# Vector-engine order of the next block's X low-half split within the main loop's group-0 step

A Trainium2 kernel in raw Bass, reviewed for correctness before it was run.

## The reference

~~~python
import numpy as np
import jax
import jax.numpy as jnp
def _softmax(x, axis=-1):
    return jax.nn.softmax(x, axis=axis)
def _gelu(x):
    return jax.nn.gelu(x, approximate=True)
def _silu(x):
    return jax.nn.silu(x)
def _sigmoid(x):
    return jax.nn.sigmoid(x)
def _layernorm(x, axis=-1, eps=1e-05):
    m = jnp.mean(x, axis=axis, keepdims=True)
    v = jnp.var(x, axis=axis, keepdims=True)
    return (x - m) / jnp.sqrt(v + eps)
def _scatter_add(tgt, idx, src, axis=0):
    return tgt.at[idx].add(src)
def _segment_sum(src, seg, n):
    return jax.ops.segment_sum(src, seg, n)
kernel_name = 'mk_cond_resid_d1_seqx_r4_2056f0'
def setup_inputs(seed: int=0):
    np.random.seed(seed)
    _w = jnp.asarray
    def _rec_inputs():
        import jax
        import jax.numpy as jnp
        _rk = jax.random.key(seed)
        x = -0.000125 + 0.9999 * jax.random.normal(jax.random.fold_in(_rk, 1), (32, 256, 256), jnp.float32)
        _lenS = 256 - jax.random.randint(jax.random.fold_in(_rk, 7), (32,), 0, max(1, 256 // 4) + 1, jnp.int32)
        _lenS2 = 256 - jax.random.randint(jax.random.fold_in(_rk, 8), (32,), 0, max(1, 256 // 4) + 1, jnp.int32)
        itok_B_0_15 = jax.random.randint(jax.random.fold_in(_rk, 11), (32,), 0, 16, jnp.int32)
        return (x, itok_B_0_15)
    x, itok_B_0_15 = _rec_inputs()
    def _L0_cond_setup():
        import jax, jax.numpy as jnp
        import numpy as np
        B, N, DIM = (32, 256, 256)
        HID = 1024
        PART = 64
        OUT = 256
        SHARED = OUT - PART
        E = 16
        key = jax.random.key(seed)
        ks = jax.random.split(key, 8)
        s = 0.02
        return {'x': jax.random.normal(ks[0], (B, N, DIM), dtype=jnp.float32), 'indices': jax.random.randint(ks[1], (B,), 0, E, dtype=jnp.int64), 'fc1_w': jax.random.normal(ks[2], (HID, DIM), dtype=jnp.float32) * s, 'fc1_b': jnp.zeros((HID,), dtype=jnp.float32), 'fc2_w': jax.random.normal(ks[3], (SHARED, HID), dtype=jnp.float32) * s, 'fc2_b': jnp.zeros((SHARED,), dtype=jnp.float32), 'experts_w': jax.random.normal(ks[4], (E, PART, HID), dtype=jnp.float32) * s, 'experts_b': jnp.zeros((E, PART), dtype=jnp.float32)}
    _L0_cond_all = _L0_cond_setup()
    _L0_cond_in = {k: v for k, v in _L0_cond_all.items() if k in ('fc1_w', 'fc1_b', 'fc2_w', 'fc2_b', 'experts_w', 'experts_b')}
    del _L0_cond_all
    return {'x': x, 'itok_B_0_15': itok_B_0_15, 'L0_cond_fc1_w': _L0_cond_in['fc1_w'], 'L0_cond_fc1_b': _L0_cond_in['fc1_b'], 'L0_cond_fc2_w': _L0_cond_in['fc2_w'], 'L0_cond_fc2_b': _L0_cond_in['fc2_b'], 'L0_cond_experts_w': _L0_cond_in['experts_w'], 'L0_cond_experts_b': _L0_cond_in['experts_b']}
def reference(x, itok_B_0_15, L0_cond_fc1_w, L0_cond_fc1_b, L0_cond_fc2_w, L0_cond_fc2_b, L0_cond_experts_w, L0_cond_experts_b):
    import jax
    import jax.numpy as jnp
    def _L0_cond_ref(x, indices, fc1_w, fc1_b, fc2_w, fc2_b, experts_w, experts_b):
        import jax, jax.numpy as jnp
        import numpy as np
        B, N, DIM = (32, 256, 256)
        HID = 1024
        PART = 64
        OUT = 256
        SHARED = OUT - PART
        E = 16
        h = jax.nn.gelu(jnp.einsum('bnd,hd->bnh', x, fc1_w) + fc1_b, approximate=False)
        shared = jnp.einsum('bnh,sh->bns', h, fc2_w) + fc2_b
        We = experts_w[indices]
        be = experts_b[indices]
        expert_x = jnp.einsum('bnh,bph->bnp', h, We) + be[:, None, :]
        return jnp.concatenate([shared, expert_x], axis=-1)
    x = x + _L0_cond_ref(x, itok_B_0_15, L0_cond_fc1_w, L0_cond_fc1_b, L0_cond_fc2_w, L0_cond_fc2_b, L0_cond_experts_w, L0_cond_experts_b)
    return x
_drawn_inputs = setup_inputs
def setup_inputs(seed=0):
    import zlib
    import numpy as np
    out = dict(_drawn_inputs(seed))
    spreads = {'L0_cond_fc1_b': (0.0, 0.1), 'L0_cond_fc2_b': (0.0, 0.1), 'L0_cond_experts_b': (0.0, 0.1)}
    factors = {}
    for name, (base, spread) in spreads.items():
        noise = np.random.default_rng([zlib.crc32(name.encode()), seed]).standard_normal(out[name].shape)
        drawn = base * np.exp(spread * noise) if base else spread * noise
        out[name] = jnp.asarray(drawn.astype(out[name].dtype))
    for name, factor in factors.items():
        out[name] = (out[name] * factor).astype(out[name].dtype)
    return out
~~~

## The kernel before

This version passed the check below.

Parts that the change does not touch are left out, as marked.

~~~python
from contextlib import ExitStack
import concourse.bass as bass
from concourse import mybir
FP32 = mybir.dt.float32
FP32R = mybir.dt.float32r
BF16 = mybir.dt.bfloat16
ALU = mybir.AluOpType
ACT = mybir.ActivationFunctionType
HI, LO = 0, 1
A, B = 0, 1
def cond_mlp_residual(nc, x, index, fc1_w, fc1_b, fc2_w, fc2_b, experts_w, experts_b, out):
    P = 128
    ROWS, SEQ, DIM = x.shape
    HID = fc1_w.shape[0]
    SHARED = fc2_w.shape[0]
    E, PART = experts_w.shape[0], experts_w.shape[1]
    OUT = SHARED + PART
    R = 2
    T = SEQ // P
    TILES = R * T
    TOK = TILES * P
    BLOCKS = ROWS // R
    D = DIM // P
    K = HID // P
    HALF = K // 2
    GROUPS = 2
    PLAIN = 2
    PAIRS = K // 2
    BANK = 512
    GELUS = 4
    SLOTS = 6
    WARM = 20
    W_A11, W_A12, W_A22, W_S1, W_S2, W_S3, W_S4, W_A21 = range(8)
    X_B11, X_B21, X_B22, X_T1, X_T2, X_T3, X_T4 = range(7)
    S_ORDER = (0, 1, 3, 2)
    BANK_A, BANK_B, BANK_C = (0, 1), 2, 3
    S = 32
    Q = P // S
    XJ = DIM // Q
    HJ = HID // Q
    PA = PART // S
    SA = SHARED // S
    M = TOK // S
# ... lines 44 to 50 left out
    with ctx:
        def sbuf(name, shape, dtype=FP32):
            return ctx.enter_context(nc.sbuf_tensor(name, shape, dtype))
        def psum(name, shape):
            return ctx.enter_context(nc.psum_tensor(name, shape, FP32))
        def sem(name):
            return ctx.enter_context(nc.semaphore(name))
# ... lines 58 to 181 left out
        LAST = BLOCKS - 1
        LAST_T = group(LAST, GROUPS - 1)
# ... lines 184 to 194 left out
        def _(sp):
# ... lines 196 to 257 left out
            for n in range(PLAIN, BLOCKS):
                if n + 3 <= LAST:
                    sp.wait_ge(x_sq, D * (n + 1))
                    load_x_pieces(n + 3)
                store(n - 2, 1)
                sp.wait_ge(stored[n % 2], 16 * R * (n // 2))
                load_x(n)
                if n + 1 <= LAST:
                    sp.wait_ge(e_sq, R * n)
                    numbers = load_experts(n + 1)
                    sp.wait_ge(resid_ready, 4 * n)
                    load_expert_bias(n + 1, numbers)
                store(n - 1, 0)
            store(LAST - 1, 1)
            store(LAST, 0)
            store(LAST, 1)
            for par in range(2):
                sp.wait_ge(stored[par], 16 * R * (BLOCKS // 2))
        @block.gpsimd
        def _(pool):
# ... lines 278 to 336 left out
            for n in range(PLAIN, BLOCKS):
                for g in range(GROUPS):
                    t = group(n, g)
                    if t > 0:
                        pair_lo(pair_at(t - 1, 0))
                        pair_lo(pair_at(t - 1, 1))
                    if g == 0 and n + 1 <= LAST:
                        x_sums_lo(n + 1)
                    if g == 1:
# ... lines 346 to 350 left out
        def _(act):
# ... lines 352 to 528 left out
            for n in range(PLAIN, BLOCKS):
                for g in range(GROUPS):
                    t = group(n, g)
                    if g == 1:
                        experts_high(n - 1, 1)
                    elif n + 1 <= LAST:
                        b_copy(n + 1)
                        x_high(n + 1)
# ... lines 537 to 542 left out
                    if t > 0:
                        lower_pair(t - 1)
                    if g == 0 and n + 1 <= LAST:
                        x_sums_high(n + 1)
            upper_pair(LAST_T)
            lower_pair(LAST_T)
            experts_high(LAST, 1)
        @block.vector
        def _(dve):
# ... lines 552 to 567 left out
            def s_square(s):
                dve.wait_ge(s_added, S_ORDER.index(s) + 1)
                nc.vector.transpose(
                    tr_ps[:, s_bank(s), :].rearrange("p (i q c) -> p i q c", i=HALF, c=S),
                    s_in[:, s].rearrange("p q i c -> p i q c")).then_inc(s_sq, 1)
            def s_low(s):
                dve.wait_ge(s_hi, S_ORDER.index(s) + 1)
                nc.vector.tensor_tensor(w1t[:, W_S1 + s, LO, :], tr_ps[:, s_bank(s), :],
                                        w1t[:, W_S1 + s, HI, :].bitcast(FP32), ALU.subtract)\
                    .then_inc(s_lo, 1)
            def w2_square(f):
                if f < 2:
                    dve.wait_ge(w2_loaded, 16 * Q)
                    dve.wait_ge(w1_lo, f + 1)
                else:
                    dve.wait_ge(w2_lo, f - 1)
                k = 2 * f
                nc.vector.transpose(
                    acc_ps[:, f % 2, 0:2 * SHARED].rearrange("p (k a c) -> p a k c", k=2, c=S),
                    w2_piece[:, :, k * S:(k + 2) * S].rearrange("p a (k c) -> p a k c", c=S))\
                    .then_inc(w2_sq, 1)
            def w2_low(f):
                dve.wait_ge(w2_hi, f + 1)
                k = 2 * f
                nc.vector.tensor_tensor(
                    w2t[:, LO, k:k + 2, PART:OUT],
                    acc_ps[:, f % 2, 0:2 * SHARED].rearrange("p (k c) -> p k c", k=2),
                    w2t[:, HI, k:k + 2, PART:OUT].bitcast(FP32), ALU.subtract)\
                    .then_inc(w2_lo, 1)
            def experts_square(n, b):
                par = n % 2
                if b == 0:
                    dve.wait_ge(e_loaded[par], 16 * R * Q * (n // 2 + 1))
                src = pieces[:, e_slot[par], :].rearrange("p (a j) -> p a j", j=HJ)
                nc.vector.transpose(
                    tr_ps[:, b, :].rearrange("p (k a c) -> p a k c", k=K, c=S),
                    src[:, PA * b:PA * (b + 1), :].rearrange("p a (k c) -> p a k c", c=S))\
                    .then_inc(e_sq, 1)
            def experts_low(n, b):
                dve.wait_ge(e_hi, R * n + b + 1)
                nc.vector.tensor_tensor(expert_columns(LO, b),
                                        tr_ps[:, b, :].rearrange("p (k c) -> p k c", k=K),
                                        expert_columns(HI, b).bitcast(FP32), ALU.subtract)\
                    .then_inc(e_lo, 1)
            def x_square(n, d):
                par = n % 2
                if d == 0:
                    dve.wait_ge(xp_loaded[par], 16 * Q * ((n + 1) // 2))
                src = pieces[:, x_slot[par], :].rearrange("p (m c d) -> p d m c", m=M, d=D)
                nc.vector.transpose(tr_ps[:, d, :].rearrange("p (m c) -> p m c", c=S),
                                    src[:, d, :, :]).then_inc(x_sq, 1)
            def x_sum(o, in0, in1):
                nc.vector.tensor_tensor(t_sum[:, o, :], in0, in1, ALU.subtract)\
                    .then_inc(t_added, 1)
            def plain_low(q):
                dve.wait_ge(h_hi, q + 1)
                nc.vector.tensor_tensor(
                    ht[:, q % SLOTS, LO, :, :].rearrange("p k t -> p (k t)"),
                    gelu[:, q % GELUS, :, :].rearrange("p k t -> p (k t)"),
                    ht[:, q % SLOTS, HI, :, :].rearrange("p k t -> p (k t)").bitcast(FP32),
                    ALU.subtract).then_inc(plain_lo, 1)
            def x1_low(d):
                dve.wait_ge(x1_hi, d + 1)
                nc.vector.tensor_tensor(xt_plain[1][:, d, LO, :], tr_ps[:, d, :],
                                        xt_plain[1][:, d, HI, :].bitcast(FP32), ALU.subtract)\
                    .then_inc(x1_lo, 1)
            def x_sums_first(n):
                if n > PLAIN:
                    dve.wait_ge(xt_lo, n - PLAIN)
                dve.wait_ge(b_copied, n - 1)
                x_sum(0, b_rows[:, SEQ:2 * SEQ], b_rows[:, 0:SEQ])
                dve.wait_ge(xb_hi, 2 * (n - 1))
                x_sum(2, tr_ps[:, 1, SEQ:2 * SEQ], b_rows[:, SEQ:2 * SEQ])
            def x_sums_last(n):
                dve.wait_ge(t_added, 4 * (n - PLAIN) + 1)
                x_sum(1, tr_ps[:, 1, SEQ:2 * SEQ], t_sum[:, 0, :])
                dve.wait_ge(t_added, 4 * (n - PLAIN) + 3)
                x_sum(3, tr_ps[:, 1, 0:SEQ], t_sum[:, 1, :])
            def x_low(n, d):
                dve.wait_ge(xb_hi, 2 * (n - PLAIN) + d + 1)
                if d == 0:
                    nc.vector.tensor_tensor(
                        xt[:, n % 2, X_B11, LO, :], b_rows[:, 0:SEQ],
                        xt[:, n % 2, X_B11, HI, :].bitcast(FP32), ALU.subtract)\
                        .then_inc(xb_lo, 1)
                else:
                    nc.vector.tensor_tensor(
                        xt[:, n % 2, X_B21:X_B22 + 1, LO, :],
                        tr_ps[:, 1, :].rearrange("p (h t) -> p h t", h=2),
                        xt[:, n % 2, X_B21:X_B22 + 1, HI, :].bitcast(FP32), ALU.subtract)\
                        .then_inc(xb_lo, 1)
            def add_c11(t):
                dve.wait_ge(s1_copied, t + 1)
                dve.wait_ge(p2_filled, t + 1)
                if t >= 1:
                    dve.wait_ge(up_gelu, 2 * t)
                nc.vector.tensor_tensor(upper[:, :, 0:SEQ], bank(BANK_C), s1, ALU.add)\
                    .then_inc(c11_added, 1)
            def add_v(t):
                dve.wait_ge(p6_filled, t + 1)
                dve.wait_ge(s5_copied, t + 1)
                if t >= 1:
                    dve.wait_ge(c12_added, t)
                nc.vector.tensor_tensor(v_sum, bank(BANK_A[t % 2]), s5, ALU.add)\
                    .then_inc(v_added, 1)
            def add_c12(t):
                dve.wait_ge(p3_filled, t + 1)
                dve.wait_ge(v_added, t + 1)
                nc.vector.tensor_tensor(upper[:, :, SEQ:2 * SEQ], bank(BANK_C), v_sum,
                                        ALU.add).then_inc(c12_added, 1)
            def add_c22(t):
                dve.wait_ge(p7_filled, t + 1)
                if t >= 1:
                    dve.wait_ge(c22_gelu, 2 * t)
                nc.vector.tensor_tensor(c22, bank(BANK_A[t % 2]), s5, ALU.add)\
                    .then_inc(c22_added, 1)
            def drain(n, b):
                dve.wait_ge(resid_ready, 4 * n + 2 * b + 2)
                for t in range(T):
                    if t == 0:
                        dve.wait_ge(tile_filled, R * n + b + 1)
                    else:
                        dve.wait_ge(fc2_done, fc2_end(n, b, PAIRS - 1))
                    dst = resid[:, n % 2, b * T + t, :]
                    for v in (HI, LO):
                        src = acc_ps[:, t, v * OUT:(v + 1) * OUT]
                        if v == LO:
                            dve.wait_ge(drained, drained_at(n, b, t) - additions(b))
                        if b == 0:
                            nc.vector.tensor_tensor(dst[:, 0:SHARED], src[:, PART:OUT],
                                                    dst[:, 0:SHARED], ALU.add)\
                                .then_inc(drained, 1)
                            nc.vector.tensor_tensor(dst[:, SHARED:OUT], src[:, 0:PART],
                                                    dst[:, SHARED:OUT], ALU.add)\
                                .then_inc(drained, 1)
                        else:
                            nc.vector.tensor_tensor(dst, src, dst, ALU.add).then_inc(drained, 1)
            for d in range(D):
                x0_low(d)
            for d in range(D):
                w1_low(0, d)
            dve.wait_ge(b1_tr, 1)
            nc.vector.tensor_copy(b1[:, :], fc1_ps[:, 3, 0:K]).then_inc(b1_ready, 1)
            for d in range(D):
                w1_low(1, d)
            w2_square(0)
            w2_square(1)
            w2_low(0)
            w2_square(2)
            w2_low(1)
            w2_square(3)
            w2_low(2)
            w2_low(3)
            dve.wait_ge(w1_lo, 2 * D)
            for b in range(R):
                experts_square(0, b)
            for b in range(R):
                experts_low(0, b)
            dve.wait_ge(e_lo, 2)
            for d in range(D):
                x_square(1, d)
            for d in range(D):
                x1_low(d)
            dve.wait_ge(x1_lo, D)
            for d in range(D):
                x_square(PLAIN, d)
            x_sums_first(PLAIN)
            x_low(PLAIN, 0)
            x_sums_last(PLAIN)
            x_low(PLAIN, 1)
            dve.wait_ge(xb_lo, 2)
            dve.wait_ge(t_added, 4)
            experts_square(1, 0)
            drain(0, 0)
            plain_low(4)
            s_square(0)
            experts_low(1, 0)
            s_low(0)
            dve.wait_ge(e_lo, 3)
            dve.wait_ge(s_lo, 1)
            s_square(1)
            s_square(3)
            plain_low(5)
            s_low(1)
            s_low(3)
            dve.wait_ge(s_lo, 3)
            s_square(2)
            s_low(2)
            plain_low(6)
            dve.wait_ge(s_lo, 4)
            for d in range(D):
                x_square(PLAIN + 1, d)
            plain_low(7)
            for n in range(PLAIN, BLOCKS):
                for g in range(GROUPS):
                    t = group(n, g)
                    if g == 0 and n + 1 <= LAST:
                        x_sums_first(n + 1)
                        x_low(n + 1, 0)
                        x_sums_last(n + 1)
                        x_low(n + 1, 1)
                    if g == 1:
                        experts_low(n - 1, 1)
                        if n + 1 <= LAST:
                            dve.wait_ge(xb_lo, 2 * n - 2)
                        else:
                            dve.wait_ge(e_lo, R * n)
                        experts_square(n, 0)
                    if g == 0:
                        drain(n - 2, 1)
                    else:
                        drain(n - 1, 0)
                    add_c11(t)
                    add_v(t)
                    if g == 1:
                        experts_low(n, 0)
                    add_c12(t)
                    if g == 0:
                        if n + 1 <= LAST:
                            dve.wait_ge(xb_lo, 2 * n - 2)
                            dve.wait_ge(t_added, 4 * (n - 1))
                        experts_square(n - 1, 1)
                        add_c22(t)
                    else:
                        if n + 2 <= LAST:
                            dve.wait_ge(e_lo, R * n + 1)
                            x_square(n + 2, 0)
                        add_c22(t)
                        if n + 2 <= LAST:
                            x_square(n + 2, 1)
            dve.wait_ge(e_lo, R * LAST)
            experts_square(LAST, 1)
            drain(LAST - 1, 1)
            experts_low(LAST, 1)
            drain(LAST, 0)
            drain(LAST, 1)
        @block.tensor
        def _(pe):
            def transposes(dst, tiles):
                for c, tile in enumerate(tiles):
                    last = nc.tensor.transpose(dst[:, c * P:(c + 1) * P], tile, ident[:, :])
                return last
            def warm(times):
                bits = ident[:, :].bitcast(BF16)
                for _ in range(times):
                    nc.tensor.matmul(fc1_ps[:, 2, 0:2 * P], bits[:, 0:P], bits,
                                     start=True, stop=True)
            def x0_banks(b):
                pe.wait_ge(x0_loaded[b], 16)
                for d in range(D):
                    last = transposes(tr_ps[:, d, b * SEQ:(b + 1) * SEQ],
                                      [feature_chunk(resid[:, 0, b * T + t, :], d)
                                       for t in range(T)])
                    if b == R - 1:
                        last.then_inc(x0_tr, 1)
            def w1_bank(half, d):
                transposes((acc_ps, tr_ps)[half][:, d, :], [
                    feature_chunk(w1_in[:, k, :], d)
                    for k in range(half * HALF, (half + 1) * HALF)]).then_inc(w1_tr, 1)
            def conv_operand(j, d, v):
                m = 2 * (j // 4) + j % 2
                slot = ((W_A11, W_A12), (W_A21, W_A22))[j // 2 % 2][d]
                return w1t[:, slot, v, m * P:(m + 1) * P]
            def conv_chunk(c):
                k = chunk_of(c // 2, c % 2)
                if c == 3:
                    pe.wait_ge(b1_ready, 1)
                if c >= 4:
                    pe.wait_ge(conv_gelu, c - 3)
                terms = [(d, w, v) for d in range(D) for w, v in ((HI, HI), (HI, LO), (LO, HI))]
                for at, (d, w, v) in enumerate(terms):
                    last = nc.tensor.matmul(fc1_ps[:, c % 4, :], conv_operand(k, d, w),
                                            xt_plain[c // K][:, d, v, :],
                                            start=(at == 0), stop=(at == len(terms) - 1))
                last.then_inc(conv_filled, 1)
            def first_chunk():
                def product(d, w, v):
                    return nc.tensor.matmul(fc1_ps[:, 0, :], conv_operand(0, d, w), xt0[:, d, v, :],
                                            start=(d == 0 and w == v), stop=(d == D - 1 and w == LO))
                for d in range(D):
                    pe.wait_ge(w1_hi, d + 1)
                    product(d, HI, HI)
                    pe.wait_ge(x0_lo, d + 1)
                    product(d, HI, LO)
                for d in range(D):
                    pe.wait_ge(w1_lo, d + 1)
                    last = product(d, LO, HI)
                last.then_inc(conv_filled, 1)
            def product(n, g, dst, w, o, fresh):
                for j in range(2):
                    ms = slice((2 * g + j) * P, (2 * g + j + 1) * P)
                    for at, (wv, xv) in enumerate(((HI, HI), (HI, LO), (LO, HI))):
                        last = nc.tensor.matmul(
                            fc1_ps[:, dst, j * SEQ:(j + 1) * SEQ], w1t[:, w, wv, ms],
                            xt[:, n % 2, o, xv, :], start=(fresh and j == 0 and at == 0),
                            stop=True, skip_group_check=True)
                return last
            def product4(t):
                n, g = t // 2 + PLAIN, t % 2
                pe.wait_ge(c22_added, t + 1)
                product(n, g, BANK_A[t % 2], W_A22, X_T4, False).then_inc(p4_filled, 1)
            def fc2(i, first, count):
                n, b, r = i // (R * PAIRS), i // PAIRS % R, i % PAIRS
                q = PAIRS * n + r
                for u in range(first, first + count):
                    j, t = u // T, u % T
                    k = chunk_of(q, j)
                    if u == 0:
                        wait_h_lo(pe, q)
                        if r == 0:
                            pe.wait_ge(e_lo, R * n + b + 1)
                        if i == 0:
                            pe.wait_ge(w2_lo, 4)
                    if r == 0 and j == 0 and i > 0:
                        pe.wait_ge(drained, drained_at(n - (1 - b), 1 - b, t))
                    ts = slice((b * T + t) * P, (b * T + t + 1) * P)
                    nc.tensor.matmul(acc_ps[:, t, :].rearrange("p (v o) -> p v o", v=2),
                                     ht[:, q % SLOTS, HI, j, ts], w2t[:, :, k, fc2_columns(b)],
                                     start=(k == 0), stop=True, skip_group_check=True)
                    last = nc.tensor.matmul(acc_ps[:, t, OUT:2 * OUT],
                                            ht[:, q % SLOTS, LO, j, ts],
                                            w2t[:, HI, k, fc2_columns(b)],
                                            start=False, stop=True, skip_group_check=True)
                    if u == 3:
                        last.then_inc(fc2_done, 1)
                    elif r == PAIRS - 1 and u == 2:
                        last.then_inc(tile_filled, 1)
            pe.wait_ge(ident_ready, 1)
            warm(WARM)
            for b in range(R):
                x0_banks(b)
            warm(WARM // 2)
            pe.wait_ge(w1_loaded[0], 16 * Q)
            for d in range(D):
                w1_bank(0, d)
            pe.wait_ge(b1_loaded, 16)
            nc.tensor.transpose(fc1_ps[:, 3, 0:K], b1_in[:, :], ident[0:K, 0:K]).then_inc(b1_tr, 1)
            first_chunk()
            pe.wait_ge(w1_loaded[1], 16 * Q)
            for d in range(D):
                pe.wait_ge(x0_lo, d + 1)
                w1_bank(1, d)
            conv_chunk(1)
            conv_chunk(2)
            conv_chunk(3)
            pe.wait_ge(w1_lo, 4)
            conv_chunk(4)
            conv_chunk(5)
            conv_chunk(6)
            conv_chunk(7)
            fc2(0, 0, 4)
            fc2(1, 0, 4)
            pe.wait_ge(x1_lo, D)
            conv_chunk(K)
            conv_chunk(K + 1)
            for at in range(4):
                fc2(2 + at, 0, 4)
                conv_chunk(K + 2 + at)
            conv_chunk(2 * K - 2)
            conv_chunk(2 * K - 1)
            for n in range(PLAIN, BLOCKS):
                for g in range(GROUPS):
                    t = group(n, g)
                    a = BANK_A[t % 2]
                    i = 6 + 4 * t
                    if t > 0:
                        product4(t - 1)
                    fc2(i, 0, 4)
                    if g == 0:
                        pe.wait_ge(xb_lo, 2 * (n - 1))
                    if t >= 2:
                        pe.wait_ge(c21_gelu, 2 * (t - 1))
                    else:
                        pe.wait_ge(conv_gelu, PLAIN * K - 3 + t)
                    product(n, g, a, W_A11, X_B11, True).then_inc(p1_filled, 1)
                    fc2(i + 1, 0, 4)
                    if t > 0:
                        pe.wait_ge(c12_added, t)
                    else:
                        pe.wait_ge(conv_gelu, PLAIN * K)
                    product(n, g, BANK_C, W_A12, X_B21, True).then_inc(p2_filled, 1)
                    if g == 0:
                        pe.wait_ge(xt_lo, n - 1)
                    if t > 0:
                        pe.wait_ge(s5_copied, t)
                    else:
                        pe.wait_ge(s_lo, 1)
                    product(n, g, BANK_B, W_S1, X_T1, True).then_inc(p5_filled, 1)
                    pe.wait_ge(s1_copied, t + 1)
                    if t == 0:
                        pe.wait_ge(s_lo, 2)
                    product(n, g, a, W_S2, X_T2, False).then_inc(p6_filled, 1)
                    fc2(i + 2, 0, 3)
                    pe.wait_ge(c11_added, t + 1)
                    if t == 0:
                        pe.wait_ge(s_lo, 3)
                    product(n, g, BANK_C, W_S4, X_B22, True).then_inc(p3_filled, 1)
                    fc2(i + 2, 3, 1)
                    fc2(i + 3, 0, 1)
                    pe.wait_ge(v_added, t + 1)
                    if t == 0:
                        pe.wait_ge(s_lo, 4)
                    product(n, g, a, W_S3, X_T3, False).then_inc(p7_filled, 1)
                    fc2(i + 3, 1, 3)
            product4(LAST_T)
            for i in range(6 + 4 * (LAST_T + 1), R * PAIRS * BLOCKS):
                fc2(i, 0, 4)
_INS = ["x", "itok_B_0_15", "L0_cond_fc1_w", "L0_cond_fc1_b", "L0_cond_fc2_w", "L0_cond_fc2_b",
        "L0_cond_experts_w", "L0_cond_experts_b"]
def kernel(**inputs):
    import numpy as np
    import concourse.bacc as bacc
    from concourse.bass_utils import run_bass_kernel_spmd
    nc = bacc.Bacc("TRN2", target_bir_lowering=False, num_devices=1)
    arrays, args = {}, []
    for name in _INS:
        a = np.ascontiguousarray(inputs[name])
        arrays[f"in_{name}"] = a
        args.append(nc.dram_tensor(f"in_{name}", a.shape, mybir.dt.from_np(a.dtype),
                                   kind="ExternalInput").ap())
    out = nc.dram_tensor("out", arrays["in_x"].shape, FP32, kind="ExternalOutput").ap()
# ... lines 989 to 992 left out
~~~

## The change

The change shortens the Vector engine's path to the additions that the TensorE waits for. In group 0 of each block, the second low-half subtraction for the next block, `x_low(n + 1, 1)`, moves from ahead of the drain to just after `add_v(t)`. `drain`, `add_c11` and `add_v` can then start earlier. The X operand is needed only when the TensorE begins block n+1, so the later position should still meet its consumer in time.

~~~diff
--- before.py
+++ after.py
@@ -764,9 +764,8 @@
                     if g == 0 and n + 1 <= LAST:
                         x_sums_first(n + 1)
                         x_low(n + 1, 0)
                         x_sums_last(n + 1)
-                        x_low(n + 1, 1)
                     if g == 1:
                         experts_low(n - 1, 1)
                         if n + 1 <= LAST:
                             dve.wait_ge(xb_lo, 2 * n - 2)
@@ -778,8 +777,10 @@
                     else:
                         drain(n - 1, 0)
                     add_c11(t)
                     add_v(t)
+                    if g == 0 and n + 1 <= LAST:
+                        x_low(n + 1, 1)
                     if g == 1:
                         experts_low(n, 0)
                     add_c12(t)
                     if g == 0:
~~~

## The check

The check is the build for the chip, then a run in the instruction-level simulator with its race detector on. The run must end, and the outputs must be finite and agree with the reference within bounds. The ways it can end:

A. it passes
B. a data race: two accesses to the same memory (SBUF, PSUM or DRAM) that nothing orders, a PSUM bank conflict among them
C. a semaphore race: a wait that different increments can meet, or an increment or clear that is not ordered with a wait and can change what the wait sees
D. deadlock or hang: instructions wait on each other for ever, whether the build finds the cycle, the simulator stops, or the run times out
E. NaN or inf turns up in an output or on the way
F. wrong values: finite, but they differ from the reference by more than the check allows
G. a read of memory that was never written or still holds another tile's data, or an access out of bounds
H. the build refuses the kernel: no space, an operand or instruction that the hardware rules do not allow, or a check of the builder such as low-precision accumulation
I. the chip stops the program with an error

## The review, before the run

Sizes: R = 2, BLOCKS = 16, LAST = 15, PLAIN = 2. The moved call runs for n = 2..14, in g = 0. It reads PSUM `tr_ps[:, 1, :]` and the HI half of `xt[:, (n+1) % 2, X_B21:X_B22 + 1]`. It writes the LO half and increments `xb_lo`.

**Consumer on the TensorE.** `pe.wait_ge(xb_lo, 2 * (n - 1))` guards block n. The prologue brings `xb_lo` to 2, and iteration n brings it to 2n. Block n+1 waits for 2n, which covers the moved call. Safe.

**Deadlock.** The moved call waits only for `xb_hi`, 2(n-1)+2. `x_sums_first(n + 1)` has already waited for that value earlier on the same engine. `add_c11` and `add_v` wait for PE and ACT work of the same step. The PE work shown needs only `xb_lo` = 2(n-1) there, which the previous iteration reached. The ACT and pool bodies are not shown. Their visible order (`b_copy`, `x_high`, later `x_sums_high`) gives no reason to need the new count early. Low risk.

**Writes to `xt`.** They now land later than before, behind the same `xb_hi` wait, so reuse against PE reads of block n-1 is no worse.

**RAW on the inputs.** `x_square(n+1, 1)` passes through `x_sq` and ACT to `xb_hi`. Safe.

**Other readers of `tr_ps` bank 1 in this step.** `x_sums_first` and `x_sums_last` stay in front of `drain` and `add_v`. `add_c12` waits `dve.wait_ge(v_added, t + 1)`, which closes them on an in-order engine.

**Reuse of `tr_ps[:, 1, :]`: least trust.** Later in the same step, `experts_square(n - 1, 1)` overwrites this bank with a transpose. The Vector order is now: `add_v`, `x_low(n + 1, 1)`, `add_c12`, two waits, `experts_square(n - 1, 1)`. The two waits look like the guard for this reuse:

- `dve.wait_ge(xb_lo, 2 * n - 2)`: for n = 2 it asks for 2. The prologue's `x_low(PLAIN, 0)` and `x_low(PLAIN, 1)` already supplied that. `x_low(3, 0)` makes it 3 and the moved call makes it 4. Covering the moved read needs 2n, so the wait is two short on every trip.
- `dve.wait_ge(t_added, 4 * (n - 1))`: at n = 2 it asks for 4, while `x_sums(3)` brings the count to 8. It is also a block behind, and it concerns a different instruction.

Before the change these stale thresholds did no harm. `x_low(n + 1, 1)` came before `drain` and `add_v`, so the self-waits on `drained` and then `v_added` in `add_c12` proved that it had finished. Now it follows `add_v`, and `v_added` proves nothing about it.

`p3_filled` does not help: PE's p3 depends on `c11_added`, which also precedes the moved call. `experts_square` with b = 1 has no wait of its own. So nothing orders the read of bank 1 before its overwrite, except program order with one `add_c12` between.

Program order alone is doubtful. The Trainium skill's VectorE page says its DRAIN does not make a same-engine read-after-write safe without a semaphore. It measures that case, not a write after a read.

The kernel itself guards same-engine reuse throughout:

- `dve.wait_ge(c12_added, t)` protects `v_sum`.
- `dve.wait_ge(e_lo, R * n + 1)` stands before `x_square(n + 2, 0)`.
- `dve.wait_ge(x1_lo, D)`, `w2_lo` and `s_lo` stand before overwrites in the prologue.

No unguarded write-after-read on this engine is visible in the passing version. That suggests the detector requires a completion wait. If it accepts in-order reuse on one engine, the version passes with correct values.

**Later reuse of the bank.** `x_square(n + 2, 1)` sits behind the `e_lo` wait, by which time the moved call is long finished. The n = LAST path does not run the moved call.

**Numerics, shapes, dtypes.** The operands and expression are unchanged. If executed in order, the values are identical.

Chances: A 29%, B 62%, C 2%, D 3%, E 0.5%, F 2%, G 1%, H 0.3%, I 0.2%.

Forecast: B.

## The result

The version failed with a data race.

~~~text
RaceCondition: Single-core race (core 0)
WRITE(tr_ps) without proper synchronization with prior op READ(tr_ps) which is DVE instruction #67, but this WRITE is only synchronized with DVE instructions through #66.
Prior Instruction I-2836 : DVE TensorTensor wait:S[xb_hi]>=4 out=[dt.float32r@xt_set+4352:[[7168, 128], [512, 2], [1, 256]]] in=[dt.float32@tr_ps_set+512:[[1024, 128], [1, 512]], dt.float32@xt_set+4096:[[7168, 128], [512, 2], [1, 256]]] op=AluOpType.subtract  update:S[xb_lo]++1
Current Instruction I-2842 : DVE StreamTranspose wait:S[t_added]>=4 out=[dt.float32@tr_ps_set+512:[[1024, 128], [32, 2], [64, 8], [1, 32]]] in=[dt.float32@pieces_set+3584:[[4096, 128], [1, 512]]]  update:S[e_sq]++1
~~~

## The repair

A later version passed the same check. Against the failing version:

~~~diff
--- before.py
+++ after.py
@@ -762,37 +762,37 @@
                 for g in range(GROUPS):
                     t = group(n, g)
                     if g == 0 and n + 1 <= LAST:
                         x_sums_first(n + 1)
                         x_low(n + 1, 0)
                         x_sums_last(n + 1)
                     if g == 1:
                         experts_low(n - 1, 1)
                         if n + 1 <= LAST:
-                            dve.wait_ge(xb_lo, 2 * n - 2)
+                            dve.wait_ge(xb_lo, 2 * n)
                         else:
                             dve.wait_ge(e_lo, R * n)
                         experts_square(n, 0)
                     if g == 0:
                         drain(n - 2, 1)
                     else:
                         drain(n - 1, 0)
                     add_c11(t)
                     add_v(t)
                     if g == 0 and n + 1 <= LAST:
                         x_low(n + 1, 1)
                     if g == 1:
                         experts_low(n, 0)
                     add_c12(t)
                     if g == 0:
                         if n + 1 <= LAST:
-                            dve.wait_ge(xb_lo, 2 * n - 2)
-                            dve.wait_ge(t_added, 4 * (n - 1))
+                            dve.wait_ge(xb_lo, 2 * n)
+                            dve.wait_ge(t_added, 4 * n)
                         experts_square(n - 1, 1)
                         add_c22(t)
                     else:
                         if n + 2 <= LAST:
                             dve.wait_ge(e_lo, R * n + 1)
                             x_square(n + 2, 0)
                         add_c22(t)
                         if n + 2 <= LAST:
                             x_square(n + 2, 1)
~~~

## Which parts matter

Each of these was run through the same check:

- only the part of the repair at lines 771 to 771 (from `dve.wait_ge(xb_lo, 2 * n - 2)`) of the failing version: failed with a data race, as before
- only the part of the repair at lines 788 to 789 (from `dve.wait_ge(xb_lo, 2 * n - 2)`) of the failing version: passed the check

## Why

The fault lies in the moved call together with an unchanged line in front of `experts_square(n - 1, 1)`. The call `x_low(n + 1, 1)` reads `tr_ps[:, 1, :]`. Later in the same g = 0 step, `experts_square(n - 1, 1)` transposes into that bank. Both are Vector instructions, and the detector wants a wait that proves the reader finished before the writer starts.

The message fits the first loop trip, n = 2:

- The prior instruction waits for `xb_hi` >= 4. In `x_low`, 2 * (n - PLAIN) + d + 1 is 4 for `x_low(3, 1)`.
- The current instruction is the transpose waiting for `t_added` >= 4. At n = 2, `4 * (n - 1)` is 4, so it is `experts_square(1, 1)`.
- Its output offset `tr_ps_set+512` is bank 1, where the reader's input also starts.

The instruction numbers fit too. If each hidden `x0_low` and `w1_low` body issues one instruction, the prologue issues 55 Vector instructions. On the trip, `x_sums_first(3)` makes 57, `x_low(3, 0)` 58, `x_sums_last(3)` 60, `drain(0, 1)` 64, `add_c11` 65 and `add_v` 66. The moved call is then #67, `add_c12` #68 and the transpose #69.

`add_c12` waits `dve.wait_ge(v_added, t + 1)`, which proves completion through `add_v`. That is "only synchronized with DVE instructions through #66".

The two waits directly before the transpose prove nothing newer. `xb_lo` is 2 after the prologue, 3 after `x_low(3, 0)` and 4 after `x_low(3, 1)`. The wait asks for `2 * n - 2` = 2, so it was already met before the trip began. `t_added` reaches 8 on this trip while the wait asks for 4.

In the passing version these thresholds were just as low. There `x_low(n + 1, 1)` stood before `drain`, `add_c11` and `add_v`, so the `v_added` wait covered it. The change moved it behind the last instruction that this wait covers. The same arithmetic holds for every n from 2 to 14, though the run shows only the first.

The runs of parts separate the repair. The part at lines 788 to 789 alone passed. The part at line 771 alone failed as before.

Line 771 stands in g = 1, after the racing pair of the same block. It guards `experts_square(n, 0)`, which writes bank 0, while the moved call reads bank 1. It has nothing to do with this fault.

Of lines 788 and 789, the arithmetic points to `dve.wait_ge(xb_lo, 2 * n)`. At n = 2 it asks for 4, and only the moved call's own increment brings `xb_lo` to 4. This is a true completion wait on the reader, so it cures the ordering and does not merely quiet the detector. It adds no deadlock of its own, because both increments that it newly needs come from earlier instructions on the same queue.

The raised `t_added` threshold covers `x_sums_last`. Its instructions stand before `add_v` and are already covered through #66, so it looks unnecessary. Lines 788 and 789 were run only together; `xb_lo` alone is not run.

No run above tells whether values would have been wrong.

## On a chip

Harm on a chip is not shown. The Trainium skill's page "VectorE: DVE Perf Modes" measures stale same-engine reads after writes without a semaphore and says that one intervening Vector instruction removes them; here the hazard is a write after a read with `add_c12` in between, a case that page does not measure. The objection may be the checker's alone, but nothing shown proves the unguarded order safe.

## The review in hindsight

The review was right, and named the exact pair, bank and missing guard. The deciding step was to ask, for each wait after the new position, which instruction it proves finished: "Now it follows `add_v`, and `v_added` proves nothing about it." It had already put numbers on the other candidate: "Covering the moved read needs 2n, so the wait is two short on every trip." That is the threshold the repair uses.

It also explained why the same low threshold had passed before. It closed the side path through PE by noting that p3 depends on `c11_added`, which precedes the moved call.

The open question was whether the detector accepts program order on one engine. The review answered it from the kernel's own habit of guarding each overwrite, and the run agreed. No real flaw shows in the steps.

## What to carry to other kernels

When an instruction moves later on its engine, list every later overwrite of what it reads, and find the wait that proves this instruction finished, counted at its new place. A wait that looks like the guard may have been idle while some other wait did the work, so compute its threshold against the semaphore's value with and without the moved increment. The race detector did not accept program order on one engine as ordering a PSUM overwrite after a read; raising the stale thresholds before the overwrite made the version pass.
